# A change to a kernel

A Trainium2 kernel in raw Bass. Each change is traced through the code before it is run; then its result is given, and at the end why.

## The inputs

The reference program's inputs, by name, type and shape:

~~~text
L0_attn_hidden_states: float32 [4, 256, 512]
L0_attn_Wq: float32 [4096, 512]
L0_attn_Wk: float32 [1024, 512]
L0_attn_Wv: float32 [1024, 512]
L0_attn_Wo: float32 [512, 4096]
L0_attn_Wg: float32 [4096, 512]
L0_attn_Win: float32 [32, 512]
L0_attn_dt_bias: float32 [32]
L0_attn_A_log_bias: float32 [32]
L0_attn_gnorm_w: float32 [128]
L0_ffn_w_gate: float32 [1376, 512]
L0_ffn_w_up: float32 [1376, 512]
L0_ffn_w_down: float32 [512, 1376]
L0_c: float32 [4, 512]
L0_wmod: float32 [512, 3072]
~~~

## The kernel

This version passes the check below. Parts that the changes do not touch are left out, as marked.

~~~python
import math
from contextlib import ExitStack
import concourse.bass as bass
from concourse import mybir
ALU = mybir.AluOpType
ACT = mybir.ActivationFunctionType
F32 = mybir.dt.float32
F32R = mybir.dt.float32r
P = 128
B, L, HID = 4, 256, 512
H, KVH, D = 32, 8, 128
CHUNK = 128
INTER = 1376
EPS = 1e-5
GRP = H // KVH
KT = HID // P
NT = B * L // P
CPB = L // CHUNK
IT = -(-INTER // P)
HALF = B * L // 2
assert CHUNK == P and D == P and CPB == 2 and HALF == 512 and GRP == 4 and NT == 8
C_ID, C_COST, C_SINT, C_COS, C_SIN, C_TRI, C_SEL, C_END = 0, 128, 384, 640, 896, 1152, 1280, 1288
LANE = 32
EXP_CAP = 1e18
# ... lines 25 to 31 stand in the diff
LAST_OF = {i: max(e for e, f in enumerate(FFN) if f[0] == i) for i in range(len(W_ORDER))}
EARLY_E = 3
POOL_W = 3
TILE = 4 * HID
LN_SETS = ((0, 2), (2, 2), (4, 2), (6, 1), (7, 1))
POOL_SETS = 2
D_FIRST = 3
HEAD_AT = {2: 0, 3: 1, 4: 2, 6: 3}
HEAD_LOAD_AT = {0: 0, 2: 1, 3: 2, 5: 3}
SERIES, INNER = (13, 11, 9, 7, 5, 3), 3
CHAIN_ABS = 3
CHAIN_SQUARE = CHAIN_ABS + 4
CHAIN_G = CHAIN_SQUARE + 1 + len(SERIES) + 4
CHAIN_DIFF = CHAIN_G + 1
CHAIN_END = CHAIN_DIFF + 2
GUARD_END = 4
SA, CA, GA, SB, CB, GB = range(6)
MODS = (SA, CA, GA, GB, SB, CB)
def split_hi(engine, hi, full):
    return engine.tensor_copy(hi, full)
def split_lo(engine, lo, full, hi):
    return engine.tensor_tensor(lo, full, hi.bitcast(F32), ALU.subtract)
def three_products(pe, out, w_hi, w_lo, x_hi, x_lo, first, last):
    pe.matmul(out, w_hi, x_hi, start=first, stop=False)
    pe.matmul(out, w_hi, x_lo, start=False, stop=False)
    return pe.matmul(out, w_lo, x_hi, start=False, stop=last)
def build(nc, x_in, cT_in, wmod_in, wq_in, wg_in, wkv_in, wo_in, win_in, rows_in, gnorm_in,
          wgu_in, wd_in, cst_in, out):
    modrow = nc.dram_tensor("modrow", (2, B * HID), F32, kind="Internal").ap()
    gT_dram = nc.dram_tensor("gT_dram", (H, B * L), F32, kind="Internal").ap()
    with ExitStack() as outer:
        place = {}
        def sb(name, shape, dt=F32, side=None):
            tensor = outer.enter_context(nc.sbuf_tensor(name, shape, dt, side=side))
            place[name] = nc.sbuf_top if side else nc.sbuf_base - 4 * math.prod(shape[1:])
            return tensor
        cst = sb("cst", [P, C_TRI])
        x1 = sb("x1", [P, NT, HID])
        hT_hi = sb("hT_hi", [P, KT, B * L], F32R, "right")
        hT_lo = sb("hT_lo", [P, KT, B * L], F32R, "right")
        tok = sb("tok", [P, NT, 2, H])
        modT = sb("modT", [P, 2, KT, B])
        gnorm = sb("gnorm", [P, 1])
        raw_pair = sb("raw_pair", [P, KT, 2 * P])
# ... lines 76 to 79 left out
class Norm:
# ... lines 81 to 121 left out
    def tensor_turn(self, pe, b):
        pe.wait_ge(self.xn_done, 2 * b + 2)
        for c in range(CPB):
            for k in range(KT):
                last = self.nc.tensor.transpose(self.ps[b][:, c, k * P:(k + 1) * P],
                                                self.x1[:, 2 * b + c, k * P:(k + 1) * P], self.ident)
        last.then_inc(self.turned, 1)
    def scalar_modulate(self, act, b):
        act.wait_ge(self.turned, b + 1)
        if b >= 2:
            act.wait_ge(self.lo_done[0], b - 1)
        for k in range(KT):
            last = self.nc.scalar.activation(
                self.hf[:, b % 2, k].rearrange("p (c i) -> p c i", c=CPB),
                self.ps[b][:, :, k * P:(k + 1) * P], ACT.Identity,
                bias=self.shift[:, k, b:b + 1], scale=self.scale[:, k, b:b + 1])
        last.then_inc(self.hf_done, 1)
    def vector_split_hi(self, dve, b):
        dve.wait_ge(self.hf_done, b + 1)
        split_hi(self.nc.vector, self.hT_hi[:, :, b * L:(b + 1) * L], self.hf[:, b % 2]).then_inc(self.hi_done, 1)
    def vector_split_lo(self, dve, b):
        hi, lo = self.hT_hi[:, :, b * L:(b + 1) * L], self.hT_lo[:, :, b * L:(b + 1) * L]
        dve.wait_ge(self.hi_done, b + 1)
        split_lo(self.nc.vector, lo, self.hf[:, b % 2], hi).then_inc(self.lo_done[0], 1)
    def pool_split_lo(self, pool, b):
        hi, lo = self.hT_hi[:, :, b * L:(b + 1) * L], self.hT_lo[:, :, b * L:(b + 1) * L]
        pool.wait_ge(self.hi_done, b + 1)
        split_lo(self.nc.gpsimd, lo, self.hf[:, b % 2], hi).then_inc(self.lo_done[1], 1)
def layer(nc, ctx, place, cst, x1, hT_hi, hT_lo, tok, modT, gnorm, ident, modrow, gT_dram,
          x_in, cT_in, wmod_in, wq_in, wg_in, wkv_in, wo_in, win_in, rows_in,
          gnorm_in, cst_in, wgu_in, wd_in, out, raw_pair):
    with ExitStack() as inner:
        def sb(name, shape, dt=F32, side=None):
            tensor = ctx.enter_context(nc.sbuf_tensor(name, shape, dt, side=side))
            place[name] = nc.sbuf_top if side else nc.sbuf_base - 4 * math.prod(shape[1:])
            return tensor
        def over(name, shape, dt, address):
# ... lines 159 to 164 stand in the diff
        wkv_hi, wkv_lo = (sb(n, [P, KT, 2 * D], F32R, "right") for n in ("wkv_hi", "wkv_lo"))
        raw_q, raw_g = sb("raw_q", [P, KT, D]), sb("raw_g", [P, KT, D])
        raw_kv, raw_o = raw_pair, sb("raw_o", [P, GRP, HID])
        q_lo, q_hi = (sb(n, [P, GRP, HALF], F32R) for n in ("q_lo", "q_hi"))
        q_late = over("q_late", [P, GRP, HALF], F32, place["q_hi"])
        x_mid = over("x_mid", [P, GRP, HID], F32, place["q_lo"])
        sg = sb("sg", [P, 2, GRP, HALF])
        dec = sb("dec", [P, 2, GRP, CPB, CHUNK])
# ... lines 173 to 179 stand in the diff
        cross = sb("cross", [P, GRP, CHUNK])
        prob, z = sb("prob", [P, GRP, CHUNK]), sb("z", [P, GRP, CHUNK])
        sq_parts = sb("sq_parts", [P, HALF], F32R)
        sq_top, sq_sum = sb("sq_top", [P // 2, HALF]), sb("sq_sum", [P // 2, HALF])
        prob_hi, prob_lo = (sb(n, [P, GRP, CHUNK], F32R) for n in ("prob_hi", "prob_lo"))
        rms = sb("rms", [P, HALF])
        z_hi, z_lo = sb("z_hi", [P, GRP, CHUNK], F32R), sb("z_lo", [P, GRP, CHUNK], F32R)
        sig = sb("sig", [P, HALF])
        q_cos, q_sin = sb("q_cos", [P, HALF]), sb("q_sin", [P, HALF])
# ... lines 189 to 195 stand in the diff
        in_sq_top = place["sq_top"]
        def small(name, shape):
            nonlocal in_sq_top
            at, in_sq_top = in_sq_top, in_sq_top + 4 * math.prod(shape[1:])
            return over(name, shape, F32, at)
# ... lines 201 to 207 stand in the diff
        win_lo = prob_hi
        rows = cross[:, 1, 0:2 * H].rearrange("p (r h) -> p r h", r=2)
        rate = cross[:, 1, 2 * H:3 * H]
        cT, sig_c = (cross[:, 2, i * KT * B:(i + 1) * KT * B] for i in range(2))
        z1, za, zs, zs2, zq, gdec = (
            raw_o[:, i // 2, i % 2 * NT * H:(i % 2 + 1) * NT * H].rearrange("p (t h) -> p t h", h=H)
            for i in range(6))
        zT = gT = [prob[0:H].rearrange("p h i -> p (h i)"), rms[0:H]]
        tri = cross[:, 0]
        hf = dec[:].rearrange("p s h c i -> p s h (c i)")
        gate_rows = dec[0:B * KT, 1, 0].rearrange("p c i -> p (c i)")
        wmod = {SA: q_late, CA: sg[:, 1], SB: x1[:, 0:4], CB: x1[:, 4:8], GA: q_late, GB: sg[:, 1]}
        ps_rows = {SA: ps_q, CA: ps_g, SB: ps_kv, CB: ps_kv, GA: ps_q, GB: ps_g}
        mod_part = [part[:].rearrange("p h i -> p (h i)") for part in (z, expg)]
        ps_modT = ps_y[:, 0:6 * KT * B].rearrange("p (m k b) -> p m k b", m=6, k=KT)
        ps_z, ps_glast = (ps_o[:, i * NT * H:(i + 1) * NT * H].rearrange("p (t h) -> p t h", h=H)
                          for i in range(2))
        ps_zT = ps_gT = [ps_x, ps_ss]
        norm = Norm(ctx, nc, norm_rows, x1, hT_hi, hT_lo, mod_early[:, 0], mod_early[:, 1], ident,
                    [pairs[1], pairs[3], pairs[2], pairs[3]], hf)
        grow = raw_o
        x_again = [raw[:].rearrange("p k d -> p (k d)") for raw in (raw_q, raw_g)] \
            + [x_mid[:, i] for i in range(GRP)] + [sg[:, 0, i] for i in range(2)]
        v_late = over("v_late", [P, D], F32, place["sq_parts"])
        prob_late = over("prob_late", [P, GRP, CHUNK], F32, place["prob_hi"])
        sq_whole = over("sq_whole", [P, HALF], F32, place["sq_sum"])
        w_hi, w_lo = (over(n, [P, 2, KT, 2 * P], F32R, place[at])
                      for n, at in (("wgu_hi", "wq_hi"), ("wgu_lo", "wq_lo")))
        raw_w = [raw_pair, over("raw_gu", [P, KT, 2 * P], F32, place["sg"] + 2 * TILE)]
        hf2 = over("hf2", [P, 2, KT, L], F32, place["wg_hi"])
        xn2 = over("xn2", [P, 4, HID], F32, place["wg_lo"])
        prod = [raw[:].rearrange("p k d -> p (k d)") for raw in (raw_q, raw_g)]
        cells_of = {n: [place[n] + i * TILE for i in range(count)] for n, count in
                    (("sig", 1), ("q_cos", 1), ("q_sin", 1), ("wkv_lo", 2), ("wkv_hi", 2),
                     ("wo_lo", 4), ("wo_hi", 4), ("dec", 20))}
        qT_at, sg_at = ([place[n] + i * TILE for i in range(2 * GRP)] for n in ("q_lo", "sg"))
# ... lines 244 to 254 left out
        raw_d += [raw_w[i % 2][:, j:j + 2].rearrange("p k n -> p (k n)")
                  for i in (len(W_ORDER) - 2, len(W_ORDER) - 1) for j in (0, 2)]
# ... lines 257 to 268 left out
        cos_k = cst[:, C_COS:C_COS + L].rearrange("p (c d) -> p c d", c=CPB)
        sin_k = cst[:, C_SIN:C_SIN + L].rearrange("p (c d) -> p c d", c=CPB)
# ... lines 271 to 287 left out
        y_ready = sem("y_ready")
# ... lines 289 to 302 left out
        sg_done = sem("sg_done")
# ... lines 304 to 314 left out
        plo_done = sem("plo_done")
        prob_done = sem("prob_done")
        sq_done = sem("sq_done")
# ... lines 318 to 320 left out
        zz_done = sem("zz_done")
# ... lines 322 to 413 left out
        def scale_sum(engine, who, t):
            engine.tensor_tensor(x1[:, t], x1[:, t], grow[:, t // CPB], ALU.mult)\
# ... lines 416 to 423 left out
        def _(sp):
# ... lines 425 to 483 left out
            def step(g, t, project, next_batch, next_group):
                if t % 2 == 0 and next_batch:
# ... lines 486 to 496 left out
            def load_w(i):
                sp.dma_start(raw_w[i % 2][:], wgu_in[W_ORDER[i]]).then_inc(w_loaded[i % 2], 16)
# ... lines 499 to 528 left out
            for i in range(POOL_W + 2, len(W_ORDER)):
                sp.wait_ge(wlo_done[1], i - 1 - POOL_W)
                load_w(i)
            for j in range(2):
                sp.wait_ge(wlo_done[1], len(W_ORDER) - 1 + j - POOL_W)
# ... lines 534 to 542 left out
        def _(pe):
# ... lines 544 to 564 left out
            def kv_chunk(g, b, c):
                bn = (b + 1) % B
                cut = slice((bn * CPB + c) * P, (bn * CPB + c + 1) * P)
# ... lines 568 to 571 left out
                if c == CPB - 1:
                    last.then_inc(kv_ready, 1)
            def kv_batch(g, b):
# ... lines 575 to 578 left out
                for c in range(CPB):
                    kv_chunk(g, b, c)
            def k_turn(g, b):
                pe.wait_ge(kr_done, g * 4 + (b + 2))
                pe.wait_ge(v_done, g * 4 + (b + 2))
                for c in range(CPB):
# ... lines 585 to 602 left out
            def mod_turn(slot):
                pe.wait_ge(rows_copied, slot + 1)
                part = mod_part[slot % 2]
                for k in range(KT):
                    last = nc.tensor.matmul(ps_modT[:, slot, k], part[:, k * P:(k + 1) * P], sel[:, 0:B],
# ... lines 608 to 733 left out
            def step(g, t, project, next_batch, next_group):
# ... lines 735 to 742 left out
                if c == 1 and next_batch:
# ... lines 744 to 746 left out
                if c == 0 and next_batch:
# ... lines 748 to 771 left out
            def square_sum_whole(g, t):
                pe.wait_ge(sq_done, g * 8 + (t + 1))
# ... lines 774 to 787 left out
            def ffn_gate(e):
                i, it, half = FFN[e]
                who, count = (0, i + 1) if i < POOL_W else (1, i + 1 - POOL_W)
                pe.wait_ge(whi_done, i + 1)
                pe.wait_ge(wlo_done[who], count)
                if half == 0:
                    pe.wait_ge(lo2_done[0], POOL_SETS)
                    pe.wait_ge(hf2_done, 2)
                else:
                    pe.wait_ge(lo2_done[1], len(LN_SETS) - POOL_SETS)
                if e > 0:
                    pe.wait_ge(gate_used, e)
                ffn_product(ps_g, i % 2, half, 0).then_inc(gate_ready, 1)
            def ffn_up(e):
                i, it, half = FFN[e]
                if e > 0:
                    pe.wait_ge(prod_done, e)
                ffn_product(ps_q, i % 2, half, 1).then_inc(up_ready, 1)
# ... lines 806 to 817 left out
            groups(pe, step, lambda t: None)
            g = KVH - 1
            scores_late(g, 4)
            cross_scores_late(g, 4)
            pe.wait_ge(kv_split, KVH)
            pe.wait_ge(kT_done, g * 4 + 3)
            kv_chunk(g, 2, 0)
            kv_chunk(g, 2, 1)
            y_product(g, 4)
            pe.wait_ge(prob_done, g * 8 + 5)
            scores_late(g, 5)
            out_with_sum(g, 4)
            square_sum_whole(g, 4)
            pe.wait_ge(zz_done, g * 8 + 5)
            y_product(g, 5)
            ln_turn(0)
            square_sum_whole(g, 5)
            k_turn(g, 2)
            pe.wait_ge(prob_done, g * 8 + 6)
            scores_late(g, 6)
            cross_scores_late(g, 6)
            out_with_sum(g, 5)
            ln_turn(1)
            pe.wait_ge(prob_done, g * 8 + 7)
            scores_late(g, 7)
            pe.wait_ge(zz_done, g * 8 + 6)
            y_exact(g, 6)
            out_with_sum(g, 6)
            square_sum_whole(g, 6)
            pe.wait_ge(zz_done, g * 8 + 7)
            y_exact(g, 7)
            ffn_gate(0)
            ffn_up(0)
            square_sum_whole(g, 7)
            out_with_sum(g, 7)
            ffn_gate(1)
# ... lines 854 to 863 stand in the diff
            pe.wait_ge(alo_done, max(e for e, f in enumerate(FFN) if f[2] == 0) + 1)
            for k in range(IT):
                pe.wait_ge(dlo_done, k + 1)
                down_product(0, k)
                down_product(1, k)
            for t in range(2, NT):
                if t == NT // 2:
                    pe.wait_ge(alo_done, len(FFN))
                pe.wait_ge(res_scaled, t - 1)
                for k in range(IT):
                    down_product(t, k)
        @block.scalar
        def _(act):
            def swap(g, t, first=False):
                act.wait_ge(q_ready, g * 8 + (t + 5))
                if not first:
                    act.wait_ge(rope_done, g * 8 + (t + 4))
                nc.scalar.activation(q_sin[0:64], ps_q[64:128, :], ACT.Copy)
                nc.scalar.activation(q_sin[64:128], ps_q[0:64, :], ACT.Copy).then_inc(swap_done, 1)
            def exp_gate(g, t):
                act.wait_ge(g_ready, g * 8 + (t + 5))
                nc.scalar.activation(sig[:], ps_g, ACT.Exp, scale=-1.0).then_inc(esig_done, 1)
            def sigmoid(g, t):
                act.wait_ge(cap_done, g * 8 + (t + 5))
                nc.scalar.activation(sig[:], sig[:], ACT.Ln, bias=1.0).then_inc(lsig_done, 1)
                act.wait_ge(lsig_done, g * 8 + (t + 5))
                nc.scalar.activation(sig[:], sig[:], ACT.Exp, scale=-1.0).then_inc(sig_done, 1)
            def exp_g(g, b):
                par = (b + 1) % 2
                act.wait_ge(dec_loaded, g * 64 + 16 * (b + 2))
                if b >= 0:
                    act.wait_ge(cross_done, g * 4 + (b + 1))
                nc.scalar.activation(expg[:], dec[:, par, :, 1], ACT.Exp).then_inc(expg_done, 1)
            def decays(g, t):
                bn, c = t // 2 % B, t % 2
                if c == 0:
                    act.wait_ge(mask_done, g * 4 + (t // 2 + 1))
                    act.wait_ge(scal_done, g * 4 + (t // 2 + 1))
                for h in range(GRP):
                    cell = dec[:, bn % 2, h, c]
                    last = nc.scalar.activation(cell, cell, ACT.Exp,
                                                bias=scal[:, bn % 2 * CPB + c, 0, h:h + 1])
                last.then_inc(dec_done, 1)
            def copy_v(g, b):
                act.wait_ge(kv_ready, g * 4 + (b + 2))
                ps_v = ps_kv.rearrange("p (c d) -> p c d", c=CPB)[:, :, D:2 * D]
# ... lines 910 to 914 left out
            def copy_kT(g, b, kT=kT_hi):
                act.wait_ge(kt_ready, g * 4 + (b + 2))
                nc.scalar.activation(kT[:, (b + 1) % 2], ps_kv[:, 0:CPB * P], ACT.Copy)\
# ... lines 918 to 943 left out
            act.dma_start(sel[:], cst_in[:, C_SEL:C_END]).then_inc(sel_loaded, 16)
            act.dma_start(tri, cst_in[:, C_TRI:C_SEL]).then_inc(small_loaded, 16)
# ... lines 946 to 1011 left out
            def squares(g, t):
                act.wait_ge(y_ready, g * 8 + (t + 1))
                nc.scalar.activation(sq_sum[:], ps_y[0:64], ACT.Square)
                nc.scalar.activation(sq_top[:], ps_y[64:128], ACT.Square).then_inc(sq_done, 1)
            def inverse_rms(g, t):
                act.wait_ge(ss_ready, g * 8 + (t + 1))
                nc.scalar.activation(rms[:], ps_ss, ACT.Ln, bias=eps_col[:], scale=1.0 / D)\
# ... lines 1019 to 1033 left out
            def step(g, t, project, next_batch, next_group):
# ... lines 1035 to 1064 left out
            def copy_v_whole(g, b):
                act.wait_ge(kv_ready, g * 4 + (b + 2))
                act.wait_ge(ss_ready, g * 8 + 4)
                ps_v = ps_kv.rearrange("p (c d) -> p c d", c=CPB)[:, :, D:2 * D]
                nc.scalar.activation(v[:, (b + 1) % 2], ps_v[:, 0], ACT.Copy)
                nc.scalar.activation(v_late[:], ps_v[:, 1], ACT.Copy).then_inc(v_done, 1)
            def squares_whole(g, t):
                act.wait_ge(y_ready, g * 8 + (t + 1))
                act.wait_ge(ss_ready, g * 8 + t)
                nc.scalar.activation(sq_whole[:], ps_y, ACT.Square).then_inc(sq_done, 1)
            def split_w_hi(i):
                act.wait_ge(w_loaded[i % 2], 16 * (i // 2 + 1))
                if i >= 2:
                    act.wait_ge(up_ready, LAST_OF[i - 2] + 1)
                nc.scalar.activation(w_hi[:, i % 2], raw_w[i % 2][:], ACT.Copy).then_inc(whi_done, 1)
            def ln_rstd(s):
                first, count = LN_SETS[s]
                span = slice(first, first + count)
                act.wait_ge(var2_done, s + 1)
                nc.scalar.activation(var[:, span], var[:, span], ACT.Ln).then_inc(lnvar2_done, 1)
                act.wait_ge(lnvar2_done, s + 1)
                nc.scalar.activation(rstd[:, span], var[:, span], ACT.Exp, scale=-0.5).then_inc(rstd2_done, 1)
            def ln_modulate(s):
                first, count = LN_SETS[s]
                b = first // CPB
# ... lines 1090 to 1099 left out
            def ffn_exp(e):
                act.wait_ge(gate_ready, e + 1)
                if e >= 2:
                    act.wait_ge(alo_done, e - 1)
                nc.scalar.activation(prod[e % 2], ps_g, ACT.Exp, scale=-1.0).then_inc(fexp_done, 1)
            def ffn_sigmoid(e):
                act.wait_ge(fcap_done, e + 1)
                nc.scalar.activation(prod[e % 2], prod[e % 2], ACT.Ln, bias=1.0).then_inc(flog_done, 1)
                act.wait_ge(flog_done, e + 1)
                nc.scalar.activation(prod[e % 2], prod[e % 2], ACT.Exp, scale=-1.0).then_inc(fsig_done, 1)
            def ffn_silu(e):
                act.wait_ge(gate_ready, e + 1)
                act.wait_ge(alo_done, e - 1)
                nc.scalar.activation(prod[e % 2], ps_g, ACT.Silu).then_inc(gate_used, 1)
            def ffn_hi(e):
                i, it, half = FFN[e]
                act.wait_ge(prod_done, e + 1)
                nc.scalar.activation(a_hi[it, half][:], prod[e % 2], ACT.Copy).then_inc(ahi_done, 1)
# ... lines 1118 to 1122 left out
            groups(act, step, lambda t: None)
            g = KVH - 1
            split_w_hi(0)
            copy_v_whole(g, 2)
            decays(g, 5)
            squares_whole(g, 4)
            ln_rstd(0)
            split_w_hi(1)
            split_prob_hi(g, 5)
            inverse_rms(g, 4)
            exp_g(g, 2)
            squares_whole(g, 5)
            ln_modulate(0)
            copy_kT(g, 2, kT_late)
            act.wait_ge(o_ready, g * 8 + 5)
            split_z_hi(g, 4)
            ln_rstd(1)
            decays(g, 6)
            inverse_rms(g, 5)
            decays(g, 7)
            act.wait_ge(o_ready, g * 8 + 6)
            split_z_hi(g, 5)
            ln_modulate(1)
            squares_whole(g, 6)
            inverse_rms(g, 6)
            act.wait_ge(o_ready, g * 8 + 7)
            split_z_hi(g, 6)
            ffn_exp(0)
            squares_whole(g, 7)
            ffn_sigmoid(0)
            ln_rstd(2)
            split_w_hi(2)
            inverse_rms(g, 7)
            ffn_hi(0)
            act.wait_ge(o_ready, g * 8 + 8)
            split_z_hi(g, 7)
# ... lines 1159 to 1178 stand in the diff
                        split_d_hi(k)
            act.wait_ge(up_ready, len(FFN))
            for k in range(D_FIRST, IT):
                split_d_hi(k)
        @block.vector
        def _(dve):
            def split_head_lo_g(g, j):
                dve.wait_ge(wh_hi_done, g * 4 + (j + 1))
                split_lo(nc.vector, wg_lo[:, j], raw_g[:], wg_hi[:, j])
            def split_head_lo_q(g, j):
                split_lo(nc.vector, wq_lo[:, j], raw_q[:], wq_hi[:, j]).then_inc(wh_split, 1)
            def split_head_lo(g, j):
                split_head_lo_g(g, j)
                split_head_lo_q(g, j)
            def split_kv_lo(g):
                dve.wait_ge(kv_hi_done, g + 1)
                split_lo(nc.vector, wkv_lo[:], raw_kv[:], wkv_hi[:]).then_inc(kv_split, 1)
            def split_o_lo(g):
                dve.wait_ge(wo_hi_done, g + 1)
                split_lo(nc.vector, wo_lo[:, 0:2], raw_o[:, 0:2], wo_hi[:, 0:2]).then_inc(wo_split, 1)
            def copy_scalars(g, b, first=False):
                t0 = (b + 1) % B * CPB
                if first:
                    dve.wait_ge(chain, CHAIN_END)
                nc.vector.tensor_copy(scal[:, t0 % 4:t0 % 4 + CPB],
                                      tok[:, t0:t0 + CPB, :, group_slice(g, b, GRP)])\
                    .then_inc(scal_done, 1)
            def split_v_lo(g, b):
                bn = (b + 1) % B
                dve.wait_ge(v_done, g * 4 + (b + 2))
                ps_v = ps_kv.rearrange("p (c d) -> p c d", c=CPB)[:, :, D:2 * D]
                split_lo(nc.vector, v_lo[:, bn % 2], ps_v, v_hi[:, bn % 2]).then_inc(vlo_done, 1)
            def rotate_k(g, b, t=0, late=False):
                ps_k = ps_kv.rearrange("p (c d) -> p c d", c=CPB)
                dve.wait_ge(v_done, g * 4 + (b + 2))
                if b >= 0:
# ... lines 1215 to 1245 left out
            def split_k_lo(g, b):
                dve.wait_ge(kT_done, g * 4 + (b + 2))
                split_lo(nc.vector, kT_lo[:, (b + 1) % 2], ps_kv[:, 0:CPB * P], kT_hi[:, (b + 1) % 2])\
# ... lines 1249 to 1309 left out
            def first_mask():
# ... lines 1311 to 1313 left out
                nc.vector.tensor_tensor(cells, cells,
                                        future[:].unsqueeze(1).broadcast_to([P, GRP * CPB, CHUNK]),
# ... lines 1316 to 1387 left out
            split_q_lo(0, -3)
            rotate_q_cos(0, -2)
            rotate_q_add(0, -2)
            chunk_end()
            decay_bias()
            cap(0, -2)
            state_weight()
            copy_scalars(0, -1, True)
            split_q_lo(0, -2)
            gate(0, -2)
            rotate_q_cos(0, -1)
            first_mask()
            rotate_q_add(0, -1)
            late_modT(4, 0.0)
            late_modT(5, 1.0)
            cap(0, -1)
            split_q_lo(0, -1)
            dve.wait_ge(zeros_done, 32)
            def probabilities(g, t, prob=prob):
                tile = t % NT
                dve.wait_ge(s_ready, g * 8 + (t + 1))
                dve.wait_ge(dec_done, g * 8 + (t + 1))
                nc.vector.tensor_tensor(prob[:], ps_s.rearrange("p (h i) -> p h i", h=GRP),
                                        dec[:, tile // 2 % 2, :, tile % 2], ALU.mult).then_inc(prob_done, 1)
            def cross_probabilities(g, t):
                b = t // 2
                dve.wait_ge(x_ready, g * 4 + (b + 1))
                dve.wait_ge(expg_done, g * 4 + (b + 1))
                for h in range(GRP):
                    last = nc.vector.scalar_tensor_tensor(
                        cross[:, h], ps_x[:, h * P:(h + 1) * P], scal[:, t % 4, 1, h:h + 1],
                        expg[:, h], ALU.mult, ALU.mult)
                last.then_inc(cross_done, 1)
            def sum_squares(g, t):
                dve.wait_ge(sq_done, g * 8 + (t + 1))
# ... lines 1423 to 1428 stand in the diff
                                        sg[:, half, :, rows_of(t)], ALU.mult).then_inc(zz_done, 1)
            def split_squares_lo(g, t):
                dve.wait_ge(sqhi_done, g * 8 + (t + 1))
                split_lo(nc.vector, sq_parts[64:128], sq_sum[:], sq_parts[0:64]).then_inc(sqlo_done, 1)
            def split_prob_lo(g, t, tail=False):
                if tail:
                    dve.wait_ge(prob_done, g * 8 + (t + 1))
                    split_hi(nc.vector, prob_hi[:], prob[:]).then_inc(phi_done, 1)
                dve.wait_ge(phi_done, g * 8 + (t + 1))
                split_lo(nc.vector, prob_lo[:], prob[:], prob_hi[:]).then_inc(plo_done, 1)
            def normed_z(g, t):
                dve.wait_ge(zz_done, g * 8 + (t + 1))
                dve.wait_ge(rms_done, g * 8 + (t + 1))
                nc.vector.tensor_tensor(z[:], z[:], rms[:].rearrange("p (h i) -> p h i", h=GRP),
                                        ALU.mult).then_inc(z_done, 1)
            def split_z_lo(g, t):
                dve.wait_ge(zhi_done, g * 8 + (t + 2))
                split_lo(nc.vector, z_lo[:], z[:], z_hi[:]).then_inc(zlo_done, 1)
            def step(g, t, project, next_batch, next_group):
                b, c = t // 2, t % 2
                heads, keys = next_group and t in HEAD_AT, next_group and t == GRP + 1
                gate(g, t - 1)
# ... lines 1451 to 1464 stand in the diff
                split_squares_lo(g, t)
                if c == 1 and (next_group or b == 0):
                    split_k_lo(g, b)
                if next_group:
                    split_q_lo(g, t)
                add_out(g, t)
                if c == 0:
                    cap(g, t)
                if heads:
                    split_head_lo(g + 1, HEAD_AT[t])
                if c == 0:
                    copy_scalars(g, b)
                if t == 0:
                    split_o_lo(g)
                probabilities(g, t + 1)
                if c == 1:
                    cap(g, t)
                normed_z(g, t)
                split_prob_lo(g, t + 1)
                split_z_lo(g, t)
                if keys:
                    split_kv_lo(g + 1)
            def gate_y(g, t):
                dve.wait_ge(sq_done, g * 8 + (t + 1))
                dve.wait_ge(zlo_done, g * 8 + (t + 1))
                dve.wait_ge(sg_done, g * 8 + 8)
                nc.vector.tensor_tensor(z[:], ps_y.rearrange("p (h i) -> p h i", h=GRP),
                                        sg[:, 1, :, rows_of(t)], ALU.mult).then_inc(zz_done, 1)
            def ln_stats(t):
                if t < POOL_TILES:
                    dve.wait_ge(residual[0], t + 1)
                else:
                    dve.wait_ge(residual[1], t - POOL_TILES + 1)
                nc.vector.bn_stats(stats[:, t], x1[:, t]).then_inc(stats2_done, 1)
                dve.wait_ge(stats2_done, t + 1)
                nc.vector.bn_aggr(mv[:, t], stats[:, t]).then_inc(mv2_done, 1)
            def scale_out(g, t):
                dve.wait_ge(ga_loaded, 16)
                dve.wait_ge(o_ready, g * 8 + (t + 1))
                nc.vector.tensor_tensor(x1[:, t - 1], ps_o, grow[:, (t - 1) // CPB], ALU.mult)\
# ... lines 1505 to 1508 left out
            def ln_variance(s):
                first, count = LN_SETS[s]
                span = slice(first, first + count)
                dve.wait_ge(mv2_done, first + count)
                nc.vector.tensor_scalar(var[:, span], mv[:, span, 1], EPS, None, ALU.add).then_inc(var2_done, 1)
            def ln_normalise(s):
                first, count = LN_SETS[s]
                dve.wait_ge(rstd2_done, s + 1)
                if s >= 2:
                    dve.wait_ge(turned2, s - 1)
                for t in range(first, first + count):
                    nc.vector.tensor_scalar(xn2[:, t % 4], x1[:, t], mv[:, t, 0:1], rstd[:, t:t + 1],
                                            ALU.subtract, ALU.mult).then_inc(xn2_done, 1)
# ... lines 1522 to 1534 left out
            def split_w_lo(i):
                dve.wait_ge(whi_done, i + 1)
                split_lo(nc.vector, w_lo[:, i % 2], raw_w[i % 2][:], w_hi[:, i % 2]).then_inc(wlo_done[1], 1)
            def ffn_cap(e):
                dve.wait_ge(fexp_done, e + 1)
                nc.vector.tensor_scalar(prod[e % 2], prod[e % 2], EXP_CAP, None, ALU.min)\
                    .then_inc(fcap_done, 1)
            def ffn_gated(e):
                dve.wait_ge(fsig_done, e + 1)
                nc.vector.tensor_tensor(prod[e % 2], ps_g, prod[e % 2], ALU.mult).then_inc(gate_used, 1)
            def ffn_prod(e):
                dve.wait_ge(gate_used, e + 1)
                dve.wait_ge(up_ready, e + 1)
                nc.vector.tensor_tensor(prod[e % 2], ps_q, prod[e % 2], ALU.mult).then_inc(prod_done, 1)
            def ffn_lo(e):
                i, it, half = FFN[e]
                dve.wait_ge(ahi_done, e + 1)
                split_lo(nc.vector, a_lo[it, half][:], prod[e % 2], a_hi[it, half][:]).then_inc(alo_done, 1)
# ... lines 1553 to 1560 left out
            ln_stats(0)
            gate(g, 3)
            ln_stats(1)
            gate_y(g, 4)
            ln_variance(0)
# ... lines 1566 to 1570 left out
            ln_normalise(0)
            rotate_k(g, 2, 4, True)
            ln_stats(2)
            normed_z(g, 4)
            copy_scalars(g, 2)
            ln_stats(3)
            ln_hi(0)
            ln_variance(1)
            split_z_lo(g, 4)
            ln_normalise(1)
            gate_y(g, 5)
            dve.wait_ge(plo_done, g * 8 + 6)
            dve.wait_ge(y_ready, g * 8 + 6)
            probabilities(g, 6)
            normed_z(g, 5)
            scale_out(g, 5)
            split_z_lo(g, 5)
            probabilities(g, 7, prob_late)
            ln_hi(1)
            gate_y(g, 6)
            cross_probabilities(g, 6)
            scale_out(g, 6)
            dve_residual(5)
            ln_stats(4)
            normed_z(g, 6)
            ln_stats(5)
            ln_variance(2)
            split_z_lo(g, 6)
            ffn_cap(0)
            gate_y(g, 7)
            ffn_gated(0)
            ln_normalise(2)
            ffn_prod(0)
            normed_z(g, 7)
            ffn_lo(0)
            scale_out(g, 7)
            split_z_lo(g, 7)
            dve_residual(6)
            ffn_cap(1)
            ln_stats(6)
            ln_variance(3)
# ... lines 1612 to 1639 stand in the diff
                        split_d_lo(k)
            for k in range(D_FIRST, IT):
                split_d_lo(k)
            dve.wait_ge(gb_loaded, 16)
            for t in range(NT):
                dve.wait_ge(down_ready, t + 1)
                if t >= 2:
                    dve.wait_ge(out_stored[t % 2], 16 * (t // 2))
                nc.vector.tensor_tensor(res[t % 2][:], down_bank(t), grow[:, t // CPB], ALU.mult)\
                    .then_inc(res_scaled, 1)
                dve.wait_ge(res_scaled, t + 1)
                nc.vector.tensor_tensor(res[t % 2][:], res[t % 2][:], x1[:, t], ALU.add).then_inc(res_done, 1)
        @block.gpsimd
        def _(pool):
            def mask(g, b):
                cells = dec[:, (b + 1) % 2].rearrange("p h c i -> p (h c) i")
                pool.wait_ge(expg_done, g * 4 + (b + 2))
                nc.gpsimd.tensor_tensor(cells, cells,
                                        future[:].unsqueeze(1).broadcast_to([P, GRP * CPB, CHUNK]),
                                        ALU.add).then_inc(mask_done, 1)
            def split_late_o(g):
                pool.wait_ge(wo_late_hi, g + 1)
                split_lo(nc.gpsimd, wo_lo[:, 2:4], raw_o[:, 2:4], wo_hi[:, 2:4]).then_inc(wo_late, 1)
            def rotate_q_sin(g, t):
                pool.wait_ge(swap_done, g * 8 + (t + 5))
                q2 = q_sin[:].rearrange("p (b i) -> p b i", b=2)
                nc.gpsimd.tensor_tensor(q2, q2, sinT, ALU.mult).then_inc(qsin_done, 1)
            nc.gpsimd.memset(silu_c, 0.0).then_inc(silu_zero, 1)
            nc.gpsimd.memset(eps_col[:], EPS)
            nc.gpsimd.memset(future[:], 0.0).then_inc(future_done, 1)
            nc.gpsimd.memset(ones[:].bitcast(F32), 1.0).then_inc(ones_done, 1)
            nc.gpsimd.memset(wo_hi[:].bitcast(F32), 0.0)
            nc.gpsimd.memset(wo_lo[:, 0:2].bitcast(F32), 0.0).then_inc(wo_split, 1)
            nc.gpsimd.memset(wo_lo[:, 2:4].bitcast(F32), 0.0).then_inc(wo_late, 1)
            nc.gpsimd.memset(z_hi[:].bitcast(F32), 0.0).then_inc(zhi_done, 1)
            nc.gpsimd.memset(z_lo[:].bitcast(F32), 0.0).then_inc(zlo_done, 1)
            pool.wait_ge(future_done, 1)
            nc.gpsimd.affine_select(out=future[:], in_=future[:], compare_op=ALU.is_ge, fill=MASKED,
                                    base=0, pattern=[[1, CHUNK]], channel_multiplier=-1)\
                .then_inc(future_done, 1)
            for b in range(B // 2, B):
                norm.pool_split_lo(pool, b)
            pool.wait_ge(tables_loaded, 16)
            for t in range(-4, 0):
                rotate_q_sin(0, t)
            def step(g, t, project, next_batch, next_group):
                b, c = t // 2, t % 2
                if project:
# ... lines 1688 to 1694 stand in the diff
                if t < 3:
                    pool.wait_ge(sums_done, KVH * NT - (NT - 1) + t + 1)
                    scale_sum(nc.gpsimd, 0, t)
                add_x(nc.gpsimd, pool, 0, t, t)
            def split_w_lo(i):
                pool.wait_ge(whi_done, i + 1)
                split_lo(nc.gpsimd, w_lo[:, i % 2], raw_w[i % 2][:], w_hi[:, i % 2]).then_inc(wlo_done[0], 1)
            def ln_lo(s):
                first, count = LN_SETS[s]
                at, full = slice(first * P, (first + count) * P), hf2[:, s % 2, :, 0:count * P]
                pool.wait_ge(hi2_done, s + 1)
                split_lo(nc.gpsimd, hT_lo[:, :, at], full, hT_hi[:, :, at]).then_inc(lo2_done[0], 1)
            def between(t):
                if t in (1, 2):
                    residual_tile(t - 1)
            groups(pool, step, between)
            residual_tile(2)
            split_w_lo(0)
            residual_tile(3)
            mask(KVH - 1, 2)
            split_w_lo(1)
            ln_lo(0)
            residual_tile(4)
            ln_lo(1)
            split_w_lo(2)
def constants():
    import numpy as np
    cst = np.zeros((P, C_END), np.float32)
    cst[:, C_ID:C_ID + P] = np.eye(P)
    cst[:, C_SEL:C_SEL + B] = np.tile(np.eye(LANE)[:, 0:B], (P // LANE, 1))
    cst[:, C_TRI:C_TRI + P] = np.triu(np.ones((P, P)))
    inv = (np.float32(1.0) / np.float32(10000.0) ** (np.arange(0, D, 2, dtype=np.float32) / np.float32(D)))
    ang = np.arange(L, dtype=np.float32)[:, None] * inv.astype(np.float32)
    cos = np.concatenate([np.cos(ang)] * 2, axis=1).astype(np.float32)
    sin = np.concatenate([-np.sin(ang), np.sin(ang)], axis=1).astype(np.float32)
    cst[:, C_COST:C_COST + L] = cos.T
    cst[:, C_SINT:C_SINT + L] = sin.T
    cst[:, C_COS:C_COS + L] = cos.reshape(CPB, P, D).transpose(1, 0, 2).reshape(P, L)
    cst[:, C_SIN:C_SIN + L] = sin.reshape(CPB, P, D).transpose(1, 0, 2).reshape(P, L)
# ... lines 1734 to 1772 left out
~~~

## The check

Each version is built for the chip and then run in the instruction-level simulator with its race detector on. The run must end, and the outputs must be finite and agree with the reference within bounds. A version can fail by a data race, a semaphore race, a deadlock, NaN or inf, wrong values, a read of memory that it has not written, or a refusal by the build. The simulator fills memory that was never written with NaN and refuses most reads of bytes that still belong to an earlier tile.

## Change 1, to the kernel above

~~~diff
--- before.py
+++ after.py
@@ -25,7 +25,7 @@
 MASKED = -1e30
 DT_FLOOR = 1e-20
 POOL_TILES = 5
-FIRST_W = 2
+FIRST_W = 3
 W_ORDER = list(range(IT)) + list(range(FIRST_W))
 FFN = [(i, it, half) for i, it in enumerate(W_ORDER)
        for half in ((0,) if i < FIRST_W else (1,) if i >= IT else (0, 1))]
@@ -159,6 +159,9 @@
             return nc.alloc_sbuf_tensor_at(name, shape, dt, offset=address)
         def sem(name):
             return ctx.enter_context(nc.semaphore(name))
+        scal = sb("scal", [P, 2 * CPB, 2, GRP])
+        eps_col = sb("eps_col", [P, 1])
+        sel = sb("sel", [P, C_END - C_SEL])
         wq_hi, wq_lo = (sb(n, [P, GRP, KT, D], F32R) for n in ("wq_hi", "wq_lo"))
         wg_hi, wg_lo = (sb(n, [P, GRP, KT, D], F32R) for n in ("wg_hi", "wg_lo"))
         wo_hi, wo_lo = (sb(n, [P, GRP, HID], F32R, "right") for n in ("wo_hi", "wo_lo"))
@@ -173,7 +176,6 @@
         kT_hi, kT_lo = (sb(n, [P, 2, CPB * CHUNK], F32R) for n in ("kT_hi", "kT_lo"))
         kT_late = over("kT_late", [P, 2, CPB * CHUNK], F32, place["kT_hi"])
         expg = sb("expg", [P, GRP, CHUNK])
-        scal = sb("scal", [P, 2 * CPB, 2, GRP])
         kr = sb("kr", [P, CPB, D])
         v = sb("v", [P, 2, D])
         v_hi, v_lo = sb("v_hi", [P, 2, CPB, D], F32R), sb("v_lo", [P, 2, CPB, D], F32R)
@@ -189,7 +191,6 @@
         k_cos, k_sin = (q_cos[:, i * CPB * D:(i + 1) * CPB * D].rearrange("p (c d) -> p c d", c=CPB)
                         for i in range(2))
         ones = sb("ones_r", [P, P], F32R)
-        eps_col = sb("eps_col", [P, 1])
         future = sb("future", [P, CHUNK])
         pairs = [ctx.enter_context(nc.psum_tensor(n, [P, 2, HALF], F32)) for n in ("ps_q_gt", "ps_kv_x", "ps_s_y", "ps_ss_o")]
         ps_q, ps_g, ps_kv, ps_x, ps_s, ps_y, ps_ss, ps_o = (pair[:, i] for pair in pairs for i in range(2))
@@ -201,7 +202,6 @@
         norm_rows = [small("stats", [P, NT, 6]), small("mv", [P, NT, 2]), small("var", [P, NT]),
                      small("rstd", [P, NT])]
         gate_mag, gate_T = (small(n, [P, 2, B, KT]) for n in ("gate_mag", "gate_T"))
-        sel = small("sel", [P, C_END - C_SEL])
         mod_early = small("mod_early", [P, 2, KT, B])
         silu_c = cross[:, 3].rearrange("p (k m) -> p k m", k=KT)
         win, win_hi = (w[:].rearrange("p (k h) -> p k h", k=KT) for w in (q_cos, sq_parts))
@@ -854,10 +854,10 @@
             out_with_sum(g, 8)
             ffn_up(1)
             ln_turn(2)
+            ffn_gate(2)
             ln_turn(3)
-            ffn_gate(2)
+            ffn_up(2)
             ln_turn(4)
-            ffn_up(2)
             for e in range(EARLY_E, len(FFN)):
                 ffn_gate(e)
                 ffn_up(e)
@@ -1159,20 +1159,19 @@
             ffn_exp(1)
             ffn_sigmoid(1)
             ln_rstd(3)
+            ln_rstd(4)
             ffn_hi(1)
+            split_w_hi(3)
+            ffn_silu(2)
             ln_modulate(2)
-            ln_rstd(4)
             ln_modulate(3)
-            ffn_exp(2)
+            ffn_hi(2)
             ln_modulate(4)
-            split_w_hi(3)
-            ffn_sigmoid(2)
-            ffn_hi(2)
             for e in range(EARLY_E, len(FFN)):
                 i, it, half = FFN[e]
+                if e == LAST_OF[i - 1] + 1 and i + 1 < len(W_ORDER):
+                    split_w_hi(i + 1)
                 ffn_silu(e)
-                if e > EARLY_E and e == LAST_OF[i - 1] + 1 and i + 1 < len(W_ORDER):
-                    split_w_hi(i + 1)
                 ffn_hi(e)
                 if e == len(FFN) - 4:
                     for k in range(D_FIRST):
@@ -1423,6 +1422,7 @@
                 nc.vector.tensor_tensor(sq_sum[:], sq_sum[:], sq_top[:], ALU.add).then_inc(sqsum_done, 1)
             def gated_y(g, t):
                 half = t // 4
+                dve.wait_ge(sq_done, g * 8 + (t + 1))
                 dve.wait_ge(zlo_done, g * 8 + (t + 1))
                 dve.wait_ge(sg_done, g * 8 + (4 * half + 4))
                 nc.vector.tensor_tensor(z[:], ps_y.rearrange("p (h i) -> p h i", h=GRP),
@@ -1451,14 +1451,12 @@
                 if c == 1:
                     split_v_lo(g, b)
                     rotate_k(g, b, t, not next_group)
-                if c == 1:
-                    sum_squares(g, t)
                 rotate_q_cos(g, t, not next_group and t > 0)
                 if c == 0:
                     cross_probabilities(g, t)
-                    sum_squares(g, t)
-                if c == 1:
+                else:
                     gated_y(g, t)
+                sum_squares(g, t)
                 rotate_q_add(g, t, not next_group)
                 if c == 0:
                     gated_y(g, t)
@@ -1612,28 +1610,26 @@
             ffn_gated(1)
             scale_out(g, 8)
             dve_residual(7)
+            ln_stats(7)
+            ln_variance(4)
             ffn_prod(1)
             ln_normalise(3)
-            ln_stats(7)
-            ln_variance(4)
             ffn_lo(1)
+            split_w_lo(3)
+            ln_normalise(4)
             ln_hi(2)
-            ln_normalise(4)
+            ffn_prod(2)
             ln_lo(2)
             ln_hi(3)
             ln_lo(3)
-            ffn_cap(2)
+            ffn_lo(2)
             ln_hi(4)
             ln_lo(4)
-            ffn_gated(2)
-            split_w_lo(3)
-            ffn_prod(2)
-            ffn_lo(2)
             for e in range(EARLY_E, len(FFN)):
                 i, it, half = FFN[e]
+                if e == LAST_OF[i - 1] + 1 and i + 1 < len(W_ORDER):
+                    split_w_lo(i + 1)
                 ffn_prod(e)
-                if e > EARLY_E and e == LAST_OF[i - 1] + 1 and i + 1 < len(W_ORDER):
-                    split_w_lo(i + 1)
                 ffn_lo(e)
                 if e == len(FFN) - 4:
                     for k in range(D_FIRST):
@@ -1688,7 +1684,7 @@
                     rotate_q_sin(g, t)
                 if t == 0:
                     split_late_o(g)
-                if c == 1 and next_batch:
+                if c == 0 and next_batch:
                     mask(g, b)
             def residual_tile(t):
                 pool.wait_ge(ga_loaded, 16)
~~~

### Trace

1. The diff in order, with what each hunk touches.
 - `FIRST_W` 2→3: `W_ORDER`, `FFN`, `LAST_OF`.
 - `scal`, `eps_col` and `sel` are allocated before `wq_hi`. `scal` leaves the run after `expg`, `eps_col` leaves its place after `ones`, and `sel` leaves the `sq_top` overlay, so `mod_early` slides down.
 - PE tail: `ffn_gate(2)` and `ffn_up(2)` move earlier between the `ln_turn` calls (ps_g, ps_q).
 - Scalar tail: `ffn_silu(2)` replaces exp/sigmoid; `split_w_hi(3)` and `ln_rstd(4)` move; in the loop `split_w_hi` precedes silu and `e > EARLY_E` goes.
 - `gated_y` gains a wait on `sq_done`; the vector step puts `sum_squares` after `gated_y` for c==1.
 - Vector tail: reordered, with cap(2) and gated(2) gone; `split_w_lo` precedes `ffn_prod` in the loop.
 - Pool: `mask` at c==0 instead of c==1.

2. FFN table. IT = 11, so `W_ORDER` has 14 entries. e=0,1,2 are i=0,1,2 half 0; i=3 has e=3,4; i=10 has e=17,18; i=11,12,13 have e=19,20,21 half 1. Every (it, half) appears once, and len(FFN) is 3+16+3 = 22, as it was with 2+18+2. `LAST_OF` is 0,1,2,4,6,...,18,19,20,21.

3. Is every weight split exactly once and in time? W0 to W3 are explicit. At e=3, i=3 and LAST_OF[2]+1 = 3, so W4 is split; e=5 gives W5, e=17 W11, e=19 W12, e=20 W13; e=21 has i+1 = 14 and does nothing. W4 waits `up_ready` 3, from `ffn_up(2)`. W12 waits LAST_OF[10]+1 = 19, from `ffn_up(18)`; W13 waits 20, from `ffn_up(19)`. Each was issued by PE with no need of the split that is waiting: `ffn_gate(5)` needs `whi_done` 5, supplied at e=3. Slots i%2 are overwritten only after both products of i-2. The low half waits `whi_done`, which implies the same condition. Closed.

4. Loads. `load_w(5)` waits `wlo_done[1]` 1 = W3, the previous user of raw slot 1. `load_w(13)` waits 9 = W11, split at e=17. The D loads into the raw_w slots wait 10 and 11 = W12 and W13, and `raw_d` takes slots of i=12, 13 in that order. Question: can the D splits at e=18 starve, since W12 is split at e=19? The raw_w entries are the last four of `raw_d`, while `D_FIRST` is 3. In the old order the j=1 wait also needed a split at e=20, later than e=18, so the first D loads cannot follow that wait. Their own lines are left out. No failure appears.

5. `gate_used` now has values 1, 2 from vector and 3 onwards from scalar. `ffn_silu(2)` waits `gate_ready` 3; `ffn_gate(2)` waits `gate_used` 2. So the two vector increments precede the scalar ones. prod[0] is rewritten by silu(2) after `alo_done` 1 (`ffn_lo(0)`), which waited for `ffn_hi(0)` too. `ffn_prod(2)` waits `gate_used` 3 and `up_ready` 3. The value silu(gate)*up is what exp/cap/log/exp/gated/prod produced. fexp, fcap, flog and fsig have no e=2 waiter left.

6. Tail deadlock walk. Scalar: rstd(3), rstd(4), hi(1), split_w_hi(3), silu(2), mod(2), mod(3), hi(2), mod(4). rstd(4) needs `var2_done` 5; vector reaches `ln_variance(4)` before `ffn_prod(1)`, needing only fsig(1) and `o_ready`, both earlier. hi(1) needs prod(1), which needs `up_ready` 2. Vector's `ffn_lo(1)` needs hi(1); `split_w_lo(3)` needs split_w_hi(3). `ln_normalise(4)` needs `turned2` 3, from `ln_turn(2)`, which follows up(1). silu(2) needs gate(2), directly after `ln_turn(2)`, with `lo2_done[0]` 2 and `wlo_done[0]` 3 from pool. PE then does `ln_turn(3)` on `xn2_done` 7, from normalise(3), already past; up(2) on `prod_done` 2; `ln_turn(4)` on 8. Vector's hi(2) follows mod(2); prod(2) follows silu(2) and up(2); `ln_hi(3)` follows mod(3), which is ahead of `ffn_hi(2)`; `ffn_lo(2)` follows hi(2); `ln_hi(4)` follows mod(4). No cycle. The inner waits of `ln_turn` and `ln_modulate` are left out; natural reuse waits (hf2_done 3, or lo2_done[1] 1 for set 4) are met by earlier items.

7. `ffn_hi(2)` now writes its cell before mod(4). Could the cell hold stats, mv or rstd in `sq_top`? It waits `prod_done` 3, and vector issues prod(2) after `ln_normalise(4)`, the last reader. Closed for any such cell. The first half-1 gate is e=4 and waits `lo2_done[1]` 3, all of sets 2 to 4.

8. Layout. cells_of "dec" covers 20 tiles of 2048 B. Without `scal` the run is dec 4, kT_hi, kT_lo, expg, kr+v, v_hi, v_lo, cross, prob, z, sq_parts, sq_top, sq_sum, prob_hi, prob_lo, rms, z_hi: 4+16 = 20, exactly. With `scal` the tiles were skewed 128 B. Now no cell touches `scal` or `z_lo`. Which cell serves which e is in left-out lines. `sel` is written by its own DMA under its own name, `eps_col` by the Pool memset; nothing overlays the new places. The sq_top overlay shrinks to 176 fp32 = 704 B, under 2048.

9. Space. Outer tensors: 60036 B. wq, wg, wo: 49152; wkv 8192; raw_q/raw_g 4096; raw_o 8192; q 16384; sg 16384: total 162436. The 20 tiles: 203396. z_lo, sig, q_cos, q_sin: 211588. scal, ones, eps_col, future: 212744. Adding sel's 32 gives 212776, against about 208 KiB. Rounding both 4-byte columns to 32 B gives 212832, still inside. Allocations in left-out lines are not in this sum.

10. `gated_y` before `sum_squares` for c==1: can vector read ps_y while scalar squares read it? The Trainium skill's PSUM page makes two engines in one bank and quadrant a collision, reads included. The new `dve.wait_ge(sq_done, g * 8 + (t + 1))` closes that. `rotate_q_cos` now precedes `sum_squares`, as it already did for c==0. PE's square sum needs `split_squares_lo`, behind both in either order, so q production cannot sit behind it. `sum_squares` remains ahead of `split_squares_lo`.

11. `mask` at c==0 waits `expg_done` g*4+b+2 and holds the next `rotate_q_sin`. `exp_g(g,b)` needs `cross_done` b+1, issued by vector in step 2b before `rotate_q_add`, and `rotate_q_sin(2b)` is already ahead of the mask. A cycle needs scalar to place exp_g after something that waits for this mask or for the `rotate_q_sin` that it holds. That step is left out; the tail places `exp_g(g, 2)` after `inverse_rms(g, 4)` and before `squares_whole(g, 5)`, which gives no cycle. exp_g's read of dec is ordered before the mask's write by the same wait, and `decays` still waits `mask_done`. The mask count per group is unchanged.

12. Weighing: the riskiest new access is `gated_y` reading ps_y ahead of `sum_squares`, closed by the added `sq_done` wait. The residual doubt is the earlier mask wait, as a hang, and the hidden cell table. The printed lines show no fault, so a pass is forecast.

Verdict before the run: it passes the check (chance of passing: 81 in 100).

### Result

The version passed the check. It also gave the right result on a Trainium2 chip.

## Why change 1 passed

A near version failed with a data race:

~~~text
PsumBankConflict: PSUM bank conflict (core 0): DVE READ(ps_s_y) and the earlier PE WRITE(ps_s_y) both use PSUM bank 5, partitions 0-31, and nothing orders them: the earlier instruction is PE instruction #335 and engine DVE is only synchronized with PE instructions through #331.
Prior Instruction I-782 :  PE Matmult wait:S[plo_done]>=R[PE_tmp_776] out=[dt.float32@ps_s_y_set+512:[[1024, 128], [1, 512]]] in=[dt.float32r@prob_lo_set:[[512, 128], [1, 512]], dt.float32r@v_hi_set+128:[[512, 128], [1, 128]]] start_tensor_calc=False stop_tensor_calc=True tile_size=(128, 128) tile_position=(0, 0)  update:S[y_ready]++1
[cut]
~~~

From that version to this one:

~~~diff
--- before.py
+++ after.py
@@ -160,4 +160,7 @@
         def sem(name):
             return ctx.enter_context(nc.semaphore(name))
+        scal = sb("scal", [P, 2 * CPB, 2, GRP])
+        eps_col = sb("eps_col", [P, 1])
+        sel = sb("sel", [P, C_END - C_SEL])
         wq_hi, wq_lo = (sb(n, [P, GRP, KT, D], F32R) for n in ("wq_hi", "wq_lo"))
         wg_hi, wg_lo = (sb(n, [P, GRP, KT, D], F32R) for n in ("wg_hi", "wg_lo"))
@@ -174,5 +177,4 @@
         kT_late = over("kT_late", [P, 2, CPB * CHUNK], F32, place["kT_hi"])
         expg = sb("expg", [P, GRP, CHUNK])
-        scal = sb("scal", [P, 2 * CPB, 2, GRP])
         kr = sb("kr", [P, CPB, D])
         v = sb("v", [P, 2, D])
@@ -190,5 +192,4 @@
                         for i in range(2))
         ones = sb("ones_r", [P, P], F32R)
-        eps_col = sb("eps_col", [P, 1])
         future = sb("future", [P, CHUNK])
         pairs = [ctx.enter_context(nc.psum_tensor(n, [P, 2, HALF], F32)) for n in ("ps_q_gt", "ps_kv_x", "ps_s_y", "ps_ss_o")]
@@ -202,5 +203,4 @@
                      small("rstd", [P, NT])]
         gate_mag, gate_T = (small(n, [P, 2, B, KT]) for n in ("gate_mag", "gate_T"))
-        sel = small("sel", [P, C_END - C_SEL])
         mod_early = small("mod_early", [P, 2, KT, B])
         silu_c = cross[:, 3].rearrange("p (k m) -> p k m", k=KT)
@@ -1423,4 +1423,5 @@
             def gated_y(g, t):
                 half = t // 4
+                dve.wait_ge(sq_done, g * 8 + (t + 1))
                 dve.wait_ge(zlo_done, g * 8 + (t + 1))
                 dve.wait_ge(sg_done, g * 8 + (4 * half + 4))
~~~

The most exposed spot is `gated_y` on odd tiles. In the original step, `sum_squares` ran before `gated_y`, and its wait on `sq_done` also covered the later PSUM read. Change 1 puts `gated_y` ahead of `sum_squares` for `c == 1`, so that cover is gone. The waits left in it, `zlo_done` and `sg_done`, say nothing of the current tile's y product.

The added `dve.wait_ge(sq_done, g * 8 + (t + 1))` restores the order. `squares` on the scalar engine first waits for `y_ready`, reads `ps_y`, then increments `sq_done`. The wait therefore puts the vector read behind both the PE write and the scalar read.

The near version lacks this wait, and its message names exactly such a pair: a DVE read of `ps_s_y` against PE instruction I-782, which writes `ps_s_y_set+512`, the `ps_y` half, and increments `y_ready`. DVE was synchronized only through PE #331, while the write is #335. The message does not name the reader's code line; `gated_y` is the likely one. Moving `scal`, `eps_col` and `sel` adds no ordering.

The rule is in the message and in the Trainium skill's PSUM page: two engines on one bank and quadrant must be ordered. The even-tile path keeps `sum_squares` before `gated_y`. The chip result was right too.

The trace in hindsight. The forecast was right. Step 10 decided it: it picked the moved `gated_y` and the new `sq_done` wait. It argued only from the scalar engine's reads of `ps_y`. The near run reported the PE write instead, which the same wait closes through `y_ready`, so the reason was incomplete.

The recount agrees on 22 FFN entries, 20 tiles, 704 B and 212776 B.

The pass settles the doubts over the earlier `mask` and over the space sum, at least for the simulator and this build. Steps 4, 6, 8, 9 and 11 rested partly on left-out lines: `raw_d`, the inner waits of `ln_turn` and `ln_modulate`, the cell table, further allocations, and the scalar step.

To carry over. When a PSUM read is moved ahead of another instruction on the same engine, list the waits that instruction carried and check that the read still follows both the PE write and any other engine's read of that bank.
